# A change to a kernel

A Trainium2 kernel in Tile for eight cores. Each change is traced through the code before it is run; then its result is given, and at the end why.

## The inputs

From the reference program:

~~~python
kernel_name = 'mk_adaln_d1_jaxref_r8_88c12a'
_drawn_inputs = setup_float32
def setup_float32(seed: int=0):
    np.random.seed(seed)
    _w = jnp.asarray
    def _L0_attn_setup():
        import math
        import jax, jax.numpy as jnp
        import numpy as np
        B, T, D = (2, 256, 256)
        NH, NKV = (32, 8)
        HD = D // NH
        key = jax.random.key(0)
        kx, kq, kk, kv, ko = jax.random.split(key, 5)
        s = 1.0 / math.sqrt(D)
        return {'x': jax.random.normal(kx, (B, T, D), dtype=jnp.float32), 'wq': jax.random.normal(kq, (D, NH * HD), dtype=jnp.float32) * s, 'wk': jax.random.normal(kk, (D, NKV * HD), dtype=jnp.float32) * s, 'wv': jax.random.normal(kv, (D, NKV * HD), dtype=jnp.float32) * s, 'wo': jax.random.normal(ko, (NH * HD, D), dtype=jnp.float32) * s}
    _L0_attn_in = _L0_attn_setup()
    def _L0_ffn_setup():
        import jax, jax.numpy as jnp
        import numpy as np
        TOP_K = 4
        key = jax.random.key(0)
        ks = jax.random.split(key, 8)
        B, S, D, E, H, HS = (2, 256, 256, 16, 128, 512)
        scaled = lambda k, shape, fan: jax.random.normal(k, shape, jnp.float32) * fan ** (-0.5)
        return {'x': jax.random.normal(ks[0], (B, S, D), jnp.float32), 'w_router': scaled(ks[1], (D, E), D), 'we1': scaled(ks[2], (E, D, H), D), 'we3': scaled(ks[3], (E, D, H), D), 'we2': scaled(ks[4], (E, H, D), H), 'ws1': scaled(ks[5], (D, HS), D), 'ws3': scaled(ks[6], (D, HS), D), 'ws2': scaled(ks[7], (HS, D), HS)}
    _L0_ffn_in = _L0_ffn_setup()
    _L0_c = _w((lambda *s: np.random.randn(*s).astype(np.float32) * 0.05)(2, 256))
    _L0_wmod = _w((lambda *s: np.random.randn(*s).astype(np.float32) * 0.05)(256, 6 * 256) * 256 ** (-0.5))
    _d = {'L0_attn_x': _L0_attn_in['x'], 'L0_attn_wq': _L0_attn_in['wq'], 'L0_attn_wk': _L0_attn_in['wk'], 'L0_attn_wv': _L0_attn_in['wv'], 'L0_attn_wo': _L0_attn_in['wo'], 'L0_ffn_w_router': _L0_ffn_in['w_router'], 'L0_ffn_we1': _L0_ffn_in['we1'], 'L0_ffn_we3': _L0_ffn_in['we3'], 'L0_ffn_we2': _L0_ffn_in['we2'], 'L0_ffn_ws1': _L0_ffn_in['ws1'], 'L0_ffn_ws3': _L0_ffn_in['ws3'], 'L0_ffn_ws2': _L0_ffn_in['ws2'], 'L0_c': _L0_c, 'L0_wmod': _L0_wmod}
    _x0 = _d['L0_attn_x']
    _d['L0_attn_x'] = jax.random.normal(jax.random.fold_in(jax.random.key(0), 1), (2, 1024, 256), dtype=_x0.dtype)
    del _x0
    return _d
def setup_float32(seed=0):
    import zlib
    import numpy as np
    out = dict(_drawn_inputs(seed))
    spreads = {}
    factors = {}
    for name, (base, spread) in spreads.items():
        noise = np.random.default_rng([zlib.crc32(name.encode()), seed]).standard_normal(out[name].shape)
        drawn = base * np.exp(spread * noise) if base else spread * noise
        out[name] = jnp.asarray(drawn.astype(out[name].dtype))
    for name, factor in factors.items():
        out[name] = (out[name] * factor).astype(out[name].dtype)
    return out
def setup_inputs():
    return {k: jnp.asarray(v).astype(jnp.bfloat16) for k, v in setup_float32(0).items()}
~~~

## The kernel

This version passes the check below.

~~~python
import concourse.bass as bass
from concourse import mybir
from concourse.libnrt import (
    PhysicalAddress,
    get_dma_mask_from_physical,
    logical_to_physical_core_id,
)
BF = mybir.dt.bfloat16
F32 = mybir.dt.float32
ACT = mybir.ActivationFunctionType
ALU = mybir.AluOpType
AX = mybir.AxisListType
ENG = mybir.EngineType
ALL8 = ("core_a", "core_b", "hbm")
QUAD = ("core_b", "hbm")
EPS = 1e-5
LIMIT = 0.0
def input_shard_spec():
    return {
        "L0_attn_x": ("core_a", None, None),
        "L0_c": ("core_a", None),
        "L0_attn_wq": (None, QUAD),
        "L0_attn_wk": (None, QUAD),
        "L0_attn_wv": (None, QUAD),
    }
def core_plan(arm):
    me = arm.logical
    base = me - me % 8
    phys = [
        logical_to_physical_core_id(base + r, arm.node_id_4, trn_type="TRN2")
        for r in range(8)
    ]
    masks = [get_dma_mask_from_physical(phys[me % 8], p) for p in phys]
    return me % 8, phys, masks
def pick(mask, n, taken=0):
    free = [e for e in range(16) if (mask & ~taken) >> e & 1]
    assert len(free) >= n
    return sum(1 << e for e in free[:n])
CHUNKS = [[(0, 1, 2, 3)], [(4, 5)], [(6, 7)]]
def kernel(tc, ins, outs):
    nc = tc.nc
    x_d = ins["L0_attn_x"]
    out_d = outs[0]
    V, S, G, T, SY = nc.vector, nc.scalar, nc.gpsimd, nc.tensor, nc.sync
    n_of = [sum(32 * len(g) for g in c) for c in CHUNKS]
    where = {}
    for ci, c in enumerate(CHUNKS):
        off = 0
        for g in c:
            for qi in g:
                where[qi] = (ci, g, off)
            off += 32 * len(g)
    with (
        tc.sbuf_pool(name="const", bufs=1) as cp,
        tc.sbuf_pool(name="work", bufs=2) as wp,
        tc.tile_pool(name="dram", bufs=1, space=bass.MemoryType.DRAM) as dp,
        tc.psum_pool(name="ps_s", bufs=2) as ps_s,
        tc.psum_pool(name="ps_o", bufs=1) as ps_o,
        tc.psum_pool(name="ps_m", bufs=3) as ps_m,
    ):
        yall = [cp.tile([n, 4, 64], BF, name=f"yall{i}") for i, n in enumerate(n_of)]
        gath = [cp.tile([n, 8, 256], BF, name=f"gath{i}") for i, n in enumerate(n_of)]
        def mt(shape, dt, name):
            return ps_m.tile(shape, dt, name=name, tag="m")
        xsb = cp.tile([128, 8, 256], BF, name="xsb")
        xt = x_d[0].rearrange("(t p) d -> p t d", p=128)
        ccol = cp.tile([128, 2], BF, name="ccol")
        wqr = cp.tile([128, 2, 64], BF, name="wqr")
        wkr = cp.tile([128, 2, 16], BF, name="wkr")
        wv = cp.tile([128, 2, 16], BF, name="wv")
        wmods = [cp.tile([128, 2, 256 * m], BF, name=f"wmod{i}") for i, m in enumerate((2, 4))]
        wmv = ins["L0_wmod"].rearrange("(p k) c -> p k c", k=2)
        SY.dma_start(out=xsb[:, 0:1, :], in_=xt[:, 0:1, :])
        S.dma_start(out=ccol[:], in_=ins["L0_c"].rearrange("o (p k) -> (o p) k", k=2))
        SY.dma_start(out=wqr[:], in_=ins["L0_attn_wq"].rearrange("(p k) c -> p k c", k=2))
        S.dma_start(out=wkr[:], in_=ins["L0_attn_wk"].rearrange("(p k) c -> p k c", k=2))
        SY.dma_start(out=wmods[0][:], in_=wmv[:, :, 0:512])
        SY.dma_start(out=xsb[:, 1:2, :], in_=xt[:, 1:2, :])
        SY.dma_start(out=wv[:], in_=ins["L0_attn_wv"].rearrange("(p k) c -> p k c", k=2))
        SY.dma_start(out=xsb[:, 2:4, :], in_=xt[:, 2:4, :])
        SY.dma_start(out=xsb[:, 4:8, :], in_=xt[:, 4:8, :])
        pid = SY.partition_id()
        rq = pid % 4
        wo = cp.tile([128, 2, 256], BF, name="wo")
        wr = cp.tile([128, 2, 16], BF, name="wr")
        w1 = cp.tile([128, 16, 2, 128], BF, name="w1")
        w3 = cp.tile([128, 16, 2, 128], BF, name="w3")
        w2 = cp.tile([128, 16, 256], BF, name="w2")
        s1 = cp.tile([128, 2, 512], BF, name="s1")
        s3 = cp.tile([128, 2, 512], BF, name="s3")
        s2 = cp.tile([128, 4, 256], BF, name="s2")
        SY.dma_start(out=wmods[1][:], in_=wmv[:, :, 512:1536])
        SY.dma_start(out=wo[:], in_=ins["L0_attn_wo"].rearrange("(p k) c -> p k c", k=2))
        SY.dma_start(out=wr[:], in_=ins["L0_ffn_w_router"].rearrange("(p k) c -> p k c", k=2))
        SY.dma_start(out=s1[:], in_=ins["L0_ffn_ws1"].rearrange("(p k) c -> p k c", k=2))
        SY.dma_start(out=s3[:], in_=ins["L0_ffn_ws3"].rearrange("(p k) c -> p k c", k=2))
        xres = []
        for ci, c in enumerate(CHUNKS):
            t = cp.tile([n_of[ci], 256], BF, name=f"xres{ci}")
            off = 0
            for g in c:
                L = 32 * len(g)
                xv = x_d[0, 128 * g[0] : 128 * g[0] + 4 * L, :].rearrange("(r i) d -> r i d", r=4)
                SY.dma_start(out=t[off : off + L, :], in_=xv[bass.ds(rq, 1), :, :].rearrange("o i d -> (o i) d"))
                off += L
            xres.append(t)
        SY.dma_start(out=w1[:], in_=ins["L0_ffn_we1"].rearrange("e (p k) h -> p e k h", k=2))
        SY.dma_start(out=w3[:], in_=ins["L0_ffn_we3"].rearrange("e (p k) h -> p e k h", k=2))
        SY.dma_start(out=s2[:], in_=ins["L0_ffn_ws2"].rearrange("(e p) d -> p e d", p=128))
        SY.dma_start(out=w2[:], in_=ins["L0_ffn_we2"].rearrange("e p d -> p e d"))
        identf = cp.tile([128, 128], F32, name="identf")
        ident = cp.tile([128, 128], BF, name="ident")
        idle = cp.tile([128, 512], BF, name="idle")
        mhalf = cp.tile([128, 2], F32, name="mhalf")
        wqp = cp.tile([128, 2, 2, 128], BF, name="wqp")
        wkp = cp.tile([128, 2, 128], BF, name="wkp")
        vaug = cp.tile([128, 8, 2, 32], BF, name="vaug")
        fold = cp.tile([128, 2, 9], BF, name="fold")
        msk = cp.tile([128, 2], F32, name="msk")
        one = cp.tile([1, 1], F32, name="one")
        def constants():
            V.memset(idle[:], 0.0)
            G.memset(identf[:], 1.0)
            G.affine_select(out=identf[:], in_=identf[:], pattern=[[-1, 128]], compare_op=ALU.is_equal, fill=0.0, base=0, channel_multiplier=1)
            V.memset(mhalf[:], -0.5)
            V.memset(wqp[:], 0.0)
            V.memset(wkp[:], 0.0)
            G.memset(vaug[:], 0.0)
            G.memset(vaug[:, :, :, 8:9], 1.0)
            G.memset(one[:], 1.0)
            V.tensor_copy(ident[:], identf[:])
            iz = identf[:].rearrange("p (g t z) -> p t g z", g=2, t=2)
            for t in range(2):
                V.reduce_sum(msk[:, t : t + 1], iz[:, t], axis=AX.XY)
            iw = ident[:].rearrange("p (t g z) -> p t g z", g=2, z=32)
            V.tensor_tensor(fold[:], iw[:, 0, :, 0:9], iw[:, 1, :, 0:9], op=ALU.add)
        def pad_weights():
            for sg, z0 in ((1.0, 0), (-1.0, 16)):
                for kk in range(2):
                    V.tensor_scalar_mul(
                        wqp[:, kk].rearrange("p j (r z) -> p r j z", z=32)[:, :, :, z0 : z0 + 8],
                        wqr[:, kk, :].rearrange("p (r j d) -> p r j d", r=4, j=2), sg)
                    V.tensor_scalar_mul(
                        wkp[:, kk, :].rearrange("p (g t z) -> p g t z", g=2, t=2)[:, :, :, z0 : z0 + 8],
                        wkr[:, kk, :].rearrange("p (g d) -> p g d", g=2).unsqueeze(2).broadcast_to([128, 2, 2, 8]), sg)
        th_c = cp.tile([128, 2], F32, name="th_c")
        sc = cp.tile([128, 2], F32, name="sc")
        sch = cp.tile([128, 2], F32, name="sch")
        sc_hi = cp.tile([128, 2], BF, name="sc_hi")
        sc_lo = cp.tile([128, 2], BF, name="sc_lo")
        def silu_c():
            S.activation(th_c[:], ccol[:], ACT.Tanh, scale=0.5)
            V.scalar_tensor_tensor(sc[:], th_c[:], 1.0, ccol[:], op0=ALU.add, op1=ALU.mult)
            V.tensor_scalar_mul(sch[:], sc[:], 0.5)
            V.tensor_copy(sc_hi[:], sch[:])
        def mod_part(sec):
            return wmods[0][:, :, 256 * sec : 256 * sec + 256] if sec < 2 else wmods[1][:, :, 256 * sec - 512 : 256 * sec - 256]
        def vecs(secs, name):
            mvp = mt([128, 4], F32, "mvp")
            for m, sec in enumerate(secs):
                wsec = mod_part(sec).rearrange("p k (c l) -> p k l c", l=2)
                for l in range(2):
                    for k in range(2):
                        T.matmul(mvp[:, 2 * m + l : 2 * m + l + 1], lhsT=wsec[:, k, l, :], rhs=sc_hi[:, k : k + 1], start=(k == 0), stop=(k == 1))
            mv = cp.tile([128, 4], F32, name=name)
            V.tensor_copy(mv[:, 0:2], mvp[:, 0:2])
            V.tensor_scalar_add(mv[:, 2:4], mvp[:, 2:4], 1.0)
            return mv
        schb = cp.tile([128, 2, 2, 128], BF, name="schb")
        def gate(sec, name):
            gp = mt([128, 256], F32, "gp")
            n = 0
            for part in range(2):
                for k in range(2):
                    T.matmul(gp[:], lhsT=schb[:, part, k, :], rhs=mod_part(sec)[:, k, :], start=(n == 0), stop=(n == 3))
                    n += 1
            mag = wp.tile([128, 256], F32, name="mag")
            sg = wp.tile([128, 256], F32, name="sg")
            o = cp.tile([128, 256], F32, name=name)
            S.activation(mag[:], gp[:], ACT.Abs, scale=2.0)
            V.tensor_scalar(sg[:], gp[:], 0.0, 0.5, op0=ALU.is_ge, op1=ALU.subtract)
            V.scalar_tensor_tensor(o[:], mag[:], 0.5, sg[:], op0=ALU.max, op1=ALU.mult)
            return o
        qt = cp.tile([128, 8, 2, 128], BF, name="qt")
        kt = cp.tile([128, 2, 1024], BF, name="kt")
        blocks = [(0,), (1,), (2, 3), (4, 5), (6, 7)]
        stq = cp.tile([128, 5], F32, name="stq")
        stk = cp.tile([128, 5], F32, name="stk")
        def pre(bi):
            tiles = blocks[bi]
            L = len(tiles)
            t0, n = tiles[0], 128 * L
            tok = slice(128 * t0, 128 * t0 + n)
            mvs = wp.tile([128, 2, 2], F32, name="mvs")
            for i, t in enumerate(tiles):
                st = wp.tile([128, 6], F32, name="st")
                V.bn_stats(st[:], xsb[:, t, :])
                V.bn_aggr(mvs[:, i, :], st[:])
            ve = wp.tile([128, 2], F32, name="ve")
            rstd = wp.tile([128, 2], F32, name="rstd")
            V.tensor_scalar_add(ve[:, :L], mvs[:, :L, 1], EPS)
            G.tensor_tensor(rstd[:, :L], ve[:, :L], mhalf[:, :L], op=ALU.pow)
            yield
            xn = wp.tile([128, 2, 256], BF, name="xn")
            for i, t in enumerate(tiles):
                V.tensor_scalar(xn[:, i, :], xsb[:, t, :], mvs[:, i, 0:1], rstd[:, i : i + 1], op0=ALU.subtract, op1=ALU.mult)
            yield
            hp = mt([128, 2, 256], BF, "hp")
            for i in range(L):
                xv = xn[:, i, :].rearrange("p (c k) -> p k c", k=2)
                for k in range(2):
                    T.transpose(hp[:, k, 128 * i : 128 * i + 128], xv[:, k, :], ident[:])
            ht = wp.tile([128, 2, 256], BF, name="ht")
            for k in range(2):
                if bi in (1, 2):
                    S.activation(ht[:, k, :n], hp[:, k, :n], ACT.Identity, bias=mva[:, k : k + 1], scale=mva[:, 2 + k : 3 + k])
                else:
                    V.tensor_scalar(ht[:, k, :n], hp[:, k, :n], mva[:, 2 + k : 3 + k], mva[:, k : k + 1], op0=ALU.mult, op1=ALU.add)
            yield
            kp = mt([128, 512], F32, "kp")
            if bi:
                spin(kp[:])
            for k in range(2):
                T.matmul(kp[:, :n], lhsT=wkp[:, k, :], rhs=ht[:, k, :n], start=(k == 0), stop=(k == 1))
            V.tensor_scalar(kt[:, 0, tok], kp[:, :n], msk[:, 0:1], -1.0e30, op0=ALU.mult, op1=ALU.max, accum_out=stk[:, bi : bi + 1])
            if bi == 0:
                V.tensor_scalar_mul(kt[:, 1, tok], kp[:, :n], msk[:, 1:2])
            else:
                S.activation(kt[:, 1, tok], kp[:, :n], ACT.Copy, scale=msk[:, 1:2])
            qp = mt([128, 2, 256], F32, "qp")
            for j in range(2):
                for k in range(2):
                    T.matmul(qp[:, j, :n], lhsT=wqp[:, k, j, :], rhs=ht[:, k, :n], start=(k == 0), stop=(k == 1))
            V.tensor_scalar(qt[:, t0 : t0 + L].rearrange("p t j q -> p j t q"), qp[:, :, :n].rearrange("p j (t q) -> p j t q", q=128), 0.0, -1.0e30, op0=ALU.add, op1=ALU.max, accum_out=stq[:, bi : bi + 1])
            vp = mt([128, 2, 2, 8], F32, "vp")
            for i in range(L):
                for k in range(2):
                    T.matmul(vp[:, i, :, :], lhsT=ht[:, k, 128 * i : 128 * i + 128], rhs=wv[:, k, :], start=(k == 0), stop=(k == 1))
            V.tensor_copy(vaug[:, t0 : t0 + L, :, 0:8], vp[:, :L])
            yield
        scale = 0.5 * 8.0 ** -0.5
        def spin(out):
            T.matmul(out, lhsT=idle[:, :128], rhs=idle[:], start=True, stop=True)
        def scores(qi, c, fill, p=None):
            sp = ps_s.tile([128, 2, 512], F32, name="sp")
            if fill:
                spin(sp[:, 0, :])
            for t in range(2):
                for g in range(2):
                    T.matmul(
                        sp[:, g, 256 * t : 256 * t + 256].rearrange("p (j q) -> p j q", j=2), lhsT=kt[64 * g : 64 * g + 64, t, 128 * c : 128 * c + 128],
                        rhs=qt[64 * g : 64 * g + 64, qi, :, :], start=True, stop=True)
            if p is None:
                p = wp.tile([128, 2, 512], BF, name="p", bufs=6)
            S.activation(p[:], sp[:], ACT.Exp, scale=scale)
            if c == qi:
                pv = p[:].rearrange("p g (j q) -> p (g j) q", q=128)
                G.affine_select(out=pv, in_=pv, pattern=[[0, 8], [1, 128]], compare_op=ALU.is_ge, fill=0.0, base=0, channel_multiplier=-1)
            return p
        def values(op, qi, c, p):
            for g in range(2):
                o = 32 * (2 * (c % 2) + g)
                T.matmul(
                    op[o : o + 32, :], lhsT=vaug[:, c, g, :], rhs=p[:, g, :],
                    start=(c < 2), stop=(c + 2 > qi), skip_group_check=True)
        ybuf = {}
        def finish_q(op, qi):
            rows = 128 if qi else 64
            osb = wp.tile([128, 512], BF, name="osb")
            V.tensor_copy(osb[:rows, :], op[:rows, :])
            return osb, rows
        def make_y(osb, rows, qi, again=False):
            tp = mt([128, 4, 2, 9], F32, "tp")
            for j in range(4):
                T.matmul(tp[:, j, :, :], lhsT=osb[:rows, 128 * j : 128 * j + 128], rhs=fold[:rows, :, :], start=True, stop=True)
            ci, grp, off = where[qi]
            i = grp.index(qi)
            if i == 0 and not again:
                ybuf[grp] = wp.tile([128, len(grp), 64], BF, name=f"y{grp[0]}", bufs=1)
            y = ybuf[grp]
            rec = wp.tile([128, 4, 2, 1], F32, name="rec")
            V.reciprocal(rec[:], tp[:, :, :, 8:9])
            yv = y[:, i, :].rearrange("p (g j d) -> p j g d", g=2, j=4)
            for g in range(2):
                V.tensor_tensor(yv[:, :, g, :], tp[:, :, g, 0:8], rec[:, :, g, :].broadcast_to([128, 4, 8]), op=ALU.mult)
            return i == len(grp) - 1
        def bound():
            mx = wp.tile([128, 2], F32, name="mx")
            V.reduce_max(mx[:, 0:1], stq[:], axis=AX.X)
            V.reduce_max(mx[:, 1:2], stk[:], axis=AX.X)
            bp = mt([1, 2, 128], F32, "bp")
            for i in range(2):
                T.matmul(bp[:, i, :], lhsT=mx[:, i : i + 1], rhs=identf[:], start=True, stop=True)
            bs = wp.tile([1, 2, 128], F32, name="bs")
            V.tensor_copy(bs[:], bp[:])
            am = wp.tile([1, 2, 4, 8], F32, name="am")
            bv = bs[:].rearrange("o i (r s z) -> o i r s z", r=4, s=2)
            V.tensor_tensor(am[:], bv[:, :, :, 0, 0:8], bv[:, :, :, 1, 0:8], op=ALU.max)
            pr = wp.tile([1, 2, 2, 8], F32, name="pr")
            av = am[:].rearrange("o i (g t) d -> o i g t d", t=2)
            for t in range(2):
                V.tensor_tensor(pr[:, t], av[:, 0, :, t, :], av[:, 1, :, 0, :], op=ALU.mult)
            sm4 = wp.tile([1, 4], F32, name="sm4")
            V.reduce_sum(sm4[:], pr[:].rearrange("o t g d -> o (t g) d"), axis=AX.X)
            flag = wp.tile([1, 4], mybir.dt.int32, name="flag")
            V.tensor_scalar(flag[:], sm4[:], LIMIT / (2 * scale), 0.0, op0=ALU.is_le, op1=ALU.is_equal)
            any_ = wp.tile([1, 1], mybir.dt.int32, name="any")
            V.reduce_max(any_[:], flag[:], axis=AX.X)
            return any_
        def subtract_max():
            low = wp.tile([128, 128], BF, name="low", bufs=1)
            rm = wp.tile([128, 16, 128], BF, name="rm", bufs=1)
            mxs = wp.tile([128, 8, 8, 8], F32, name="mxs", bufs=1)
            top = wp.tile([128, 8, 2, 2, 2], F32, name="top", bufs=1)
            r8 = wp.tile([128, 2], F32, name="r8", bufs=1)
            G.memset(low[:], 0.0)
            G.affine_select(out=low[:], in_=low[:], pattern=[[-1, 128]], compare_op=ALU.is_ge, fill=-1.0e38, base=0, channel_multiplier=1)
            G.memset(rm[:], 0.0)
            G.memset(mxs[:], -3.0e38)
            for qi in range(8):
                for c in range(qi + 1):
                    sp = ps_s.tile([128, 2, 512], F32, name="sp")
                    for j in range(2):
                        for t in range(2):
                            for g in range(2):
                                T.matmul(
                                    sp[:, g, 256 * j + 128 * t : 256 * j + 128 * t + 128], lhsT=qt[64 * g : 64 * g + 64, qi, j, :],
                                    rhs=kt[64 * g : 64 * g + 64, t, 128 * c : 128 * c + 128], start=(j + t == 0), stop=(c < qi), skip_group_check=True)
                    if c == qi:
                        for g in range(2):
                            T.matmul(sp[:, g, :].rearrange("p (h k) -> p h k", h=4), lhsT=ident[:], rhs=low[:].unsqueeze(1).broadcast_to([128, 4, 128]), start=False, stop=True, skip_group_check=True)
                    V.reduce_max(mxs[:, qi, c, :], sp[:].rearrange("p g (h k) -> p (g h) k", k=128), axis=AX.X)
            V.reduce_max(top[:].rearrange("p q g j t -> p q (g j t)"), mxs[:].rearrange("p q c h -> p q h c"), axis=AX.X)
            rv = rm[:].rearrange("p (q j) (g t z) -> p g q j t z", j=2, g=2, t=2)
            for g in range(2):
                V.tensor_scalar_mul(rv[:, g, :, :, :, 8], top[:, :, g, :, :], -1.0)
            rp = ps_s.tile([128, 16, 128], BF, name="rp", tag="sp")
            for i in range(16):
                T.transpose(rp[:, i, :], rm[:, i, :], ident[:])
            qf = qt[:].rearrange("p q j n -> p (q j) n")
            V.tensor_tensor(qf, qf, rp[:], op=ALU.add)
            for t in range(2):
                V.reduce_sum(r8[:, t : t + 1], identf[:].rearrange("p (g t z) -> p t g z", g=2, t=2)[:, t, :, 8], axis=AX.X)
                V.tensor_scalar_add(kt[:, t, :], kt[:, t, :], r8[:, t : t + 1])
        def send_y(cc, sem, grp):
            ci, _, off = where[grp[0]]
            y = ybuf[grp]
            L = 32 * len(grp)
            for arm in tc.SwitchCoreId([ENG.Pool], n=256):
                rank, phys, masks = core_plan(arm)
                b4, s = rank - rank % 4, rank % 4
                taken, trs = 0, []
                for r in range(4):
                    m = pick(masks[b4 + r], 4, taken)
                    taken |= m
                    pa = PhysicalAddress.from_phys(phys[b4 + r])
                    lo = L * r % 128
                    trs.append(bass.RemoteDMATransfer(
                        dma_engine_mask=m,
                        srcs=[y[lo : lo + L, L * r // 128, :]],
                        dsts=[bass.Dst(yall[ci][off : off + L, s, :], rid=pa.rid, pnc=pa.pnc, write_sem=sem.sem)],
                    ))
                cc.remote_dma_fused(trs)
        def ffn(cc, ci):
            n = n_of[ci]
            yield
            yield
            cc.wait_inc(ysem[ci], 16 * len(CHUNKS[ci]), acquire=[yall[ci][:]])
            ytp = mt([128, 2, n], BF, "ytp")
            yv = yall[ci][:].rearrange("p s e -> p (s e)").rearrange("p (c k) -> p k c", k=2)
            for k in range(2):
                T.transpose(ytp[:, k, :], yv[:, k, :], ident[:n, :n])
            yt = wp.tile([128, 2, n], BF, name="yt")
            V.tensor_copy(yt[:], ytp[:])
            yield
            ap = mt([n, 256], F32, "ap")
            for k in range(2):
                T.matmul(ap[:], lhsT=yt[:, k, :], rhs=wo[:, k, :], start=(k == 0), stop=(k == 1))
            x1 = wp.tile([n, 256], F32, name="x1")
            V.tensor_tensor(x1[:], ap[:], ga[:n, :], op=ALU.mult)
            V.tensor_tensor(x1[:], x1[:], xres[ci][:], op=ALU.add)
            st = wp.tile([n, 6], F32, name="st2")
            mv2 = wp.tile([n, 2], F32, name="mv2")
            V.bn_stats(st[:], x1[:])
            V.bn_aggr(mv2[:], st[:])
            ve = wp.tile([n, 1], F32, name="ve2")
            rstd = wp.tile([n, 1], F32, name="rstd2")
            V.tensor_scalar_add(ve[:], mv2[:, 1:2], EPS)
            G.tensor_tensor(rstd[:], ve[:], mhalf[:n, 0:1], op=ALU.pow)
            yield
            xn = wp.tile([n, 256], BF, name="xn2")
            V.tensor_scalar(xn[:], x1[:], mv2[:, 0:1], rstd[:], op0=ALU.subtract, op1=ALU.mult)
            yield
            hp = mt([128, 2, n], BF, "hp2")
            xv = xn[:].rearrange("p (c k) -> p k c", k=2)
            for k in range(2):
                T.transpose(hp[:, k, :], xv[:, k, :], ident[:n, :n])
            ht = wp.tile([128, 2, n], BF, name="ht2")
            for k in range(2):
                V.tensor_scalar(ht[:, k, :], hp[:, k, :], mvb[:, 2 + k : 3 + k], mvb[:, k : k + 1], op0=ALU.mult, op1=ALU.add)
            yield "hold"
            lp = mt([n, 16], F32, "lp")
            for k in range(2):
                T.matmul(lp[:], lhsT=ht[:, k, :], rhs=wr[:, k, :], start=(k == 0), stop=(k == 1))
            last = ci == len(CHUNKS) - 1
            cbs = wp.tile([128, 16, n], BF, name="cbs")
            m = 256 // n
            groups = [list(range(e, e + m)) for e in list(range(16, 20, m)) + list(range(0, 16, m))]
            gg = wp.tile([128, 20, n], BF, name="gg")
            cw = wp.tile([n, 16], BF, name="cw")
            def router():
                lg = wp.tile([n, 16], F32, name="lg")
                V.tensor_copy(lg[:], lp[:])
                m8 = wp.tile([n, 8], F32, name="m8")
                V.max(m8[:], lg[:])
                nm = wp.tile([n, 1], F32, name="nm")
                V.tensor_scalar_mul(nm[:], m8[:, 0:1], -1.0)
                ex = wp.tile([n, 16], F32, name="ex")
                S.activation(ex[:], lg[:], ACT.Exp, bias=nm[:])
                em = wp.tile([n, 16], F32, name="em")
                sm = wp.tile([n, 1], F32, name="sm")
                V.scalar_tensor_tensor(em[:], lg[:], m8[:, 3:4], ex[:], op0=ALU.is_ge, op1=ALU.mult, accum_out=sm[:])
                rs = wp.tile([n, 1], F32, name="rs")
                V.reciprocal(rs[:], sm[:])
                V.tensor_scalar(cw[:], em[:], rs[:], 0.4, op0=ALU.mult, op1=ALU.mult)
            def spread():
                if last:
                    for h in range(2):
                        cb = mt([128, 8, n], F32, "cb")
                        for e in range(8):
                            T.matmul(cb[:, e, :], lhsT=cw[:, 8 * h + e : 8 * h + e + 1].broadcast_to([n, 128]), rhs=ident[:n, :n], start=True, stop=True)
                        S.copy(cbs[:, 8 * h : 8 * h + 8, :], cb[:])
                else:
                    cp_ = mt([16, n], BF, "cwp")
                    T.transpose(cp_[:], cw[:], ident[:n, :n])
                    cwt = wp.tile([16, n], BF, name="cwt")
                    V.tensor_copy(cwt[:], cp_[:])
                    cd = dp.tile([16, n], BF, name=f"cd{ci}")
                    SY.dma_start(out=cd[:], in_=cwt[:])
                    SY.dma_start(out=cbs[:], in_=cd[:].partition_broadcast(128))
            def products(grp):
                ab = mt([128, 2, 256], F32, "ab")
                for x, (we, ws) in enumerate(((w1, s1), (w3, s3))):
                    for i, e in enumerate(grp):
                        for k in range(2):
                            lw = we[:, e, k, :] if e < 16 else ws[:, k, 128 * (e - 16) : 128 * (e - 16) + 128]
                            T.matmul(ab[:, x, i * n : i * n + n], lhsT=lw, rhs=ht[:, k, :], start=(k == 0), stop=(k == 1))
                return ab
            def gated(grp, ab):
                th = wp.tile([128, 256], F32, name="th", bufs=3)
                S.activation(th[:], ab[:, 0, :], ACT.Tanh, scale=0.5)
                u = wp.tile([128, 256], F32, name="u", bufs=3)
                V.scalar_tensor_tensor(u[:], th[:], 1.0, ab[:, 0, :], op0=ALU.add, op1=ALU.mult)
                go = gg[:, grp[0] : grp[0] + m, :].rearrange("p e n -> p (e n)")
                if grp[0] >= 16:
                    V.scalar_tensor_tensor(go, u[:], 0.1, ab[:, 1, :], op0=ALU.mult, op1=ALU.mult)
                else:
                    V.tensor_tensor(go, u[:], ab[:, 1, :], op=ALU.mult)
            def weigh(e0, e1):
                V.tensor_tensor(gg[:, e0:e1, :], gg[:, e0:e1, :], cbs[:, e0:e1, :], op=ALU.mult)
            prev = None
            for gi in range(len(groups) + 1):
                if gi < len(groups):
                    ab = products(groups[gi])
                    if gi == 0:
                        router()
                if prev:
                    gated(*prev)
                    if last and prev[0][0] < 16:
                        weigh(prev[0][0], prev[0][0] + m)
                    elif prev[0][-1] in (7, 15):
                        weigh(prev[0][-1] - 7, prev[0][-1] + 1)
                prev = (groups[gi], ab) if gi < len(groups) else None
                yield
                if gi == 0:
                    spread()
            xo = wp.tile([n, 256], BF, name="xo")
            order = list(range(16, 20)) + list(range(16))
            if n == 128:
                acc = mt([n, 256], F32, "moe")
                for i, e in enumerate(order):
                    rw = w2[:, e, :] if e < 16 else s2[:, e - 16, :]
                    T.matmul(acc[:], lhsT=gg[:, e, :], rhs=rw, start=(i == 0), stop=(i == 19))
                    if i % 4 == 3 and i < 19:
                        yield
                t2 = wp.tile([n, 256], F32, name="t2f")
                V.tensor_tensor(t2[:], acc[:], gb[:], op=ALU.mult)
                V.tensor_tensor(xo[:], t2[:], x1[:], op=ALU.add)
            else:
                acc = mt([128, 2, n], F32, "moet")
                for h in range(2):
                    for i, e in enumerate(order):
                        rw = w2[:, e, 128 * h : 128 * h + 128] if e < 16 else s2[:, e - 16, 128 * h : 128 * h + 128]
                        T.matmul(acc[:, h, :], lhsT=rw, rhs=gg[:, e, :], start=(i == 0), stop=(i == 19))
                    if h == 0:
                        yield
                t2 = wp.tile([128, 2, n], BF, name="t2")
                for h in range(2):
                    S.activation(t2[:, h, :], acc[:, h, :], ACT.Copy, scale=gbc[:, h : h + 1])
                fp = mt([n, 256], BF, "fp")
                for h in range(2):
                    T.transpose(fp[:, 128 * h : 128 * h + 128], t2[:, h, :], ident[:])
                V.tensor_tensor(xo[:], fp[:], x1[:], op=ALU.add)
            send_out(cc, osem[ci], ci, xo)
            store(cc, osem[ci], ci)
        def send_out(cc, sem, ci, xo):
            for arm in tc.SwitchCoreId([ENG.Pool], n=256):
                rank, phys, masks = core_plan(arm)
                pa = PhysicalAddress.from_phys(phys[0])
                cc.remote_dma_fused([bass.RemoteDMATransfer(
                    dma_engine_mask=pick(masks[0], 8),
                    srcs=[xo[:]],
                    dsts=[bass.Dst(gath[ci][:, rank, :], rid=pa.rid, pnc=pa.pnc, write_sem=sem.sem)],
                )])
        def store(cc, sem, ci):
            for arm in tc.SwitchCoreId([ENG.Pool, ENG.SP], n=256):
                rank, phys, masks = core_plan(arm)
                if rank == 0:
                    cc.wait_inc(sem, 64, acquire=[gath[ci][:]])
                    off = 0
                    for g in CHUNKS[ci]:
                        L = 32 * len(g)
                        for b in range(2):
                            ov = out_d[b, 128 * g[0] : 128 * g[0] + 4 * L, :].rearrange("(s i) d -> i s d", s=4)
                            SY.dma_start(out=ov, in_=gath[ci][off : off + L, 4 * b : 4 * b + 4, :])
                        off += L
        with tc.collective(
            replica_groups=[list(range(8))],
            shared_outs=[t[:] for t in yall + gath],
            sems=2 * len(CHUNKS),
        ) as cc:
            ysem, osem = cc.sems[: len(CHUNKS)], cc.sems[len(CHUNKS) :]
            pres = [pre(bi) for bi in range(len(blocks))]
            with tc.manual_schedule(engines={ENG.PE, ENG.Activation, ENG.DVE, ENG.Pool}):
                constants()
                next(pres[0])
                dm = mt([128, 512], F32, "dm")
                for _ in range(10):
                    spin(dm[:])
                silu_c()
                pad_weights()
                next(pres[0])
                mva = vecs((0, 1), "mva")
                next(pres[0])
                next(pres[1])
                next(pres[0])
                next(pres[1])
                next(pres[1])
                next(pres[2])
            with tc.manual_schedule(engines={ENG.PE, ENG.Activation}):
                def prep():
                    nonlocal ga, gb, mvb, gbc, unsafe
                    next(pres[1])
                    next(pres[2])
                    yield
                    next(pres[2])
                    next(pres[3])
                    yield
                    next(pres[2])
                    next(pres[3])
                    V.tensor_copy(schb[:, 0, :, :], sc_hi[:].unsqueeze(2).broadcast_to([128, 2, 128]))
                    V.tensor_tensor(sc_lo[:], sch[:], sc_hi[:], op=ALU.subtract)
                    V.tensor_copy(schb[:, 1, :, :], sc_lo[:].unsqueeze(2).broadcast_to([128, 2, 128]))
                    yield
                    next(pres[3])
                    next(pres[4])
                    yield
                    next(pres[3])
                    next(pres[4])
                    yield
                    next(pres[4])
                    yield
                    next(pres[4])
                    yield
                    unsafe = bound()
                    yield
                    mvb = vecs((3, 4), "mvb")
                    yield
                    ga = gate(2, "ga")
                    yield
                    gb = gate(5, "gb")
                    yield
                    gbp = mt([128, 2], F32, "gbp")
                    for h in range(2):
                        T.matmul(gbp[:, h : h + 1], lhsT=gb[0:1, 128 * h : 128 * h + 128], rhs=one[:], start=True, stop=True)
                    gbc = cp.tile([128, 2], F32, name="gbc")
                    V.tensor_copy(gbc[:], gbp[:])
                    prep_busy[0] = False
                ga = gb = mvb = gbc = unsafe = None
                bg = [prep()]
                units = [(qi, c) for qi in range(8) for c in range(qi + 1)]
                ops = {}
                pend, todo = [], []
                def flush():
                    qi = pend[0][0]
                    batch = [w for w in pend if w[0] == qi][:2]
                    if len(batch) < 2 and batch[0][1] != qi:
                        return
                    del pend[: len(batch)]
                    for _, c, p in batch:
                        if c == 0:
                            ops[qi] = ps_o.tile([128, 512], F32, name="op")
                        values(ops[qi], qi, c, p)
                    if c == qi:
                        todo.append((qi, finish_q(ops[qi], qi)))
                def guard(live):
                    assert not [qi for qi in ops if qi > 3] and all(q > 3 for q, _, _ in live)
                    flag = nc.values_load(unsafe[0:1, 0:1], engines=(ENG.PE, ENG.Activation, ENG.DVE, ENG.Pool))
                    with tc.If(flag != 0, preferred_fallthrough_block=False):
                        subtract_max()
                        for qi in range(4):
                            op = ps_o.tile([128, 512], F32, name="op")
                            for c in range(qi + 1):
                                values(op, qi, c, scores(qi, c, False))
                            make_y(*finish_q(op, qi), qi, again=True)
                        for qi, c, p in live:
                            scores(qi, c, False, p)
                def after(live=None):
                    while todo:
                        qi, (osb, rows) = todo.pop(0)
                        if make_y(osb, rows, qi):
                            ci, grp, off = where[qi]
                            if ci == 0:
                                guard(pend + [live])
                            send_y(cc, ysem[ci], grp)
                            if grp == CHUNKS[ci][-1]:
                                bg.append(ffn(cc, ci))
                held, prep_busy = [], [True]
                def background():
                    for b in bg[:2]:
                        if b is not bg[0] and b in held:
                            continue
                        step = next(b, "end")
                        if step == "end":
                            bg.remove(b)
                        elif step == "hold":
                            held.append(b)
                for qi, c in units:
                    p = scores(qi, c, not (bg and (bg[0] in held or prep_busy[0])))
                    after((qi, c, p))
                    if len(pend) >= 2:
                        flush()
                    pend.append((qi, c, p))
                    background()
                while pend:
                    flush()
                    after()
                while bg:
                    background()
~~~

## The check

Each version is built for the chip and then run in the instruction-level simulator with its race detector on. The run must end, and the outputs must be finite and agree with the reference within bounds. A version can fail by a data race, a semaphore race, a deadlock, NaN or inf, wrong values, a read of memory that it has not written, or a refusal by the build. The simulator fills memory that was never written with NaN and refuses most reads of bytes that still belong to an earlier tile. Tile gives a tile its slot at its first write; tiles of one tag take their slots in the order in which the code first writes them, while other ready work may be reordered; a deadlock over slots is found when the kernel is built.

## Change 1, to the kernel above

~~~diff
--- before.py
+++ after.py
@@ -118,6 +118,7 @@
         fold = cp.tile([128, 2, 9], BF, name="fold")
         msk = cp.tile([128, 2], F32, name="msk")
         one = cp.tile([1, 1], F32, name="one")
+        low = cp.tile([128, 128], F32, name="low")
         def constants():
             V.memset(idle[:], 0.0)
             G.memset(identf[:], 1.0)
@@ -128,6 +129,8 @@
             G.memset(vaug[:], 0.0)
             G.memset(vaug[:, :, :, 8:9], 1.0)
             G.memset(one[:], 1.0)
+            G.memset(low[:], 0.0)
+            G.affine_select(out=low[:], in_=low[:], pattern=[[-1, 128]], compare_op=ALU.is_ge, fill=-1.0e38, base=0, channel_multiplier=1)
             V.tensor_copy(ident[:], identf[:])
             iz = identf[:].rearrange("p (g t z) -> p t g z", g=2, t=2)
             for t in range(2):
@@ -308,32 +311,27 @@
             V.reduce_max(any_[:], flag[:], axis=AX.X)
             return any_
         def subtract_max():
-            low = wp.tile([128, 128], BF, name="low", bufs=1)
             rm = wp.tile([128, 16, 128], BF, name="rm", bufs=1)
-            mxs = wp.tile([128, 8, 8, 8], F32, name="mxs", bufs=1)
-            top = wp.tile([128, 8, 2, 2, 2], F32, name="top", bufs=1)
+            mxs = wp.tile([128, 8, 2, 4, 2], F32, name="mxs", bufs=1)
+            top = wp.tile([128, 8, 4, 2], F32, name="top", bufs=1)
             r8 = wp.tile([128, 2], F32, name="r8", bufs=1)
-            G.memset(low[:], 0.0)
-            G.affine_select(out=low[:], in_=low[:], pattern=[[-1, 128]], compare_op=ALU.is_ge, fill=-1.0e38, base=0, channel_multiplier=1)
-            G.memset(rm[:], 0.0)
-            G.memset(mxs[:], -3.0e38)
+            V.memset(rm[:], 0.0)
+            V.memset(mxs[:], -3.0e38)
             for qi in range(8):
-                for c in range(qi + 1):
-                    sp = ps_s.tile([128, 2, 512], F32, name="sp")
-                    for j in range(2):
-                        for t in range(2):
-                            for g in range(2):
-                                T.matmul(
-                                    sp[:, g, 256 * j + 128 * t : 256 * j + 128 * t + 128], lhsT=qt[64 * g : 64 * g + 64, qi, j, :],
-                                    rhs=kt[64 * g : 64 * g + 64, t, 128 * c : 128 * c + 128], start=(j + t == 0), stop=(c < qi), skip_group_check=True)
-                    if c == qi:
+                for lo in range(0, qi + 1, 4):
+                    n = 128 * (min(lo + 4, qi + 1) - lo)
+                    for i in range(4):
+                        j, t = i // 2, i % 2
+                        sp = ps_s.tile([128, 2, 512], F32, name="sp")
                         for g in range(2):
-                            T.matmul(sp[:, g, :].rearrange("p (h k) -> p h k", h=4), lhsT=ident[:], rhs=low[:].unsqueeze(1).broadcast_to([128, 4, 128]), start=False, stop=True, skip_group_check=True)
-                    V.reduce_max(mxs[:, qi, c, :], sp[:].rearrange("p g (h k) -> p (g h) k", k=128), axis=AX.X)
-            V.reduce_max(top[:].rearrange("p q g j t -> p q (g j t)"), mxs[:].rearrange("p q c h -> p q h c"), axis=AX.X)
+                            T.matmul(sp[:, g, :n], lhsT=qt[64 * g : 64 * g + 64, qi, j, :], rhs=kt[64 * g : 64 * g + 64, t, 128 * lo : 128 * lo + n], start=True, stop=True)
+                        if lo + 4 > qi:
+                            V.tensor_tensor(sp[:, :, n - 128 : n], sp[:, :, n - 128 : n], low[:].unsqueeze(1).broadcast_to([128, 2, 128]), op=ALU.add)
+                        V.reduce_max(mxs[:, qi, lo // 4, i, :], sp[:, :, :n], axis=AX.X)
+            V.tensor_tensor(top[:], mxs[:, :, 0], mxs[:, :, 1], op=ALU.max)
             rv = rm[:].rearrange("p (q j) (g t z) -> p g q j t z", j=2, g=2, t=2)
             for g in range(2):
-                V.tensor_scalar_mul(rv[:, g, :, :, :, 8], top[:, :, g, :, :], -1.0)
+                V.tensor_scalar_mul(rv[:, g, :, :, :, 8], top[:, :, :, g].rearrange("p q (j t) -> p q j t", j=2), -1.0)
             rp = ps_s.tile([128, 16, 128], BF, name="rp", tag="sp")
             for i in range(16):
                 T.transpose(rp[:, i, :], rm[:, i, :], ident[:])
@@ -576,6 +574,12 @@
                     yield
                     mvb = vecs((3, 4), "mvb")
                     yield
+                    assert not [qi for qi, _, _ in pend if qi > 3]
+                    flag = nc.values_load(unsafe[0:1, 0:1], engines=(ENG.PE, ENG.DVE))
+                    with tc.If(flag == 0, preferred_fallthrough_block=False) as safe:
+                        pass
+                    with safe.Else():
+                        subtract_max()
                     ga = gate(2, "ga")
                     yield
                     gb = gate(5, "gb")
@@ -603,25 +607,24 @@
                         values(ops[qi], qi, c, p)
                     if c == qi:
                         todo.append((qi, finish_q(ops[qi], qi)))
-                def guard(live):
-                    assert not [qi for qi in ops if qi > 3] and all(q > 3 for q, _, _ in live)
+                def again():
                     flag = nc.values_load(unsafe[0:1, 0:1], engines=(ENG.PE, ENG.Activation, ENG.DVE, ENG.Pool))
-                    with tc.If(flag != 0, preferred_fallthrough_block=False):
-                        subtract_max()
+                    with tc.If(flag == 0, preferred_fallthrough_block=False) as safe:
+                        pass
+                    with safe.Else():
                         for qi in range(4):
                             op = ps_o.tile([128, 512], F32, name="op")
                             for c in range(qi + 1):
-                                values(op, qi, c, scores(qi, c, False))
+                                pg = wp.tile([128, 2, 512], BF, name="pg")
+                                values(op, qi, c, scores(qi, c, False, pg))
                             make_y(*finish_q(op, qi), qi, again=True)
-                        for qi, c, p in live:
-                            scores(qi, c, False, p)
-                def after(live=None):
+                def after():
                     while todo:
                         qi, (osb, rows) = todo.pop(0)
                         if make_y(osb, rows, qi):
                             ci, grp, off = where[qi]
                             if ci == 0:
-                                guard(pend + [live])
+                                again()
                             send_y(cc, ysem[ci], grp)
                             if grp == CHUNKS[ci][-1]:
                                 bg.append(ffn(cc, ci))
@@ -637,7 +640,7 @@
                             held.append(b)
                 for qi, c in units:
                     p = scores(qi, c, not (bg and (bg[0] in held or prep_busy[0])))
-                    after((qi, c, p))
+                    after()
                     if len(pend) >= 2:
                         flush()
                     pend.append((qi, c, p))
~~~

### Trace

1. The diff, in order.
 - Constant `low` [128,128] F32 moves into `cp`; `constants()` gains a Pool memset and an in-place `affine_select` for it.
 - `subtract_max` loses its BF `low`. `mxs` becomes [128,8,2,4,2] and `top` [128,8,4,2]. The memsets go to V, and up to four key blocks share one matmul into `sp` (tag "sp", 2 slots of 2 banks). The mask is a V add in PSUM.
 - `prep()` gains an assert, a flag load on PE and DVE, an empty `If`, and `Else: subtract_max()`.
 - `guard` becomes `again`: flag on four engines, new tag "pg" (2 slots), no recomputation of live `p`.
 - `after` loses its argument.

2. `low`. Its bytes are written by `G.memset(low[:], 0.0)` and then `affine_select` with pattern -1 and multiplier 1. Zero stays where p - k >= 0, and -1.0e38 goes where k > p. In `subtract_max`, `lhsT=qt[...]` puts queries on output partitions and keys on columns, so k > p is the future. The sign is right. The only reader is V, under the same name, after `constants()` has been traced, and Tile orders Pool before DVE. It is F32 in SBUF beside an F32 PSUM operand.

3. Where does `subtract_max` land among the units? Each unit ends with one `background()`, so prep step s runs at unit s-1.
 - Step 1 runs at unit 0. Steps 4 to 7 contain the four `next(pres[4])`. Step 8 is `bound()`, step 9 is `mvb`, and step 10 begins with the assert, at unit 9.
 - The units are (0,0); (1,0),(1,1); (2,0..2); (3,0..3). Unit 9 is (3,3) and unit 10 is (4,0).
 - The fourth `next(pres[4])`, at unit 6, runs the part of `pre` that writes `kt` and `qt`. All projections are therefore traced before `bound`, and `bound` before the load of `unsafe`.

4. `pend` by hand.
 - u0 leaves [(0,0)] and u1 leaves [(0,0),(1,0)]. u2 flushes (0,0); u3 flushes both qi 1 entries and leaves [(2,0)]. u5 flushes (2,0),(2,1) and leaves [(2,2)].
 - u6 leaves [(2,2),(3,0)]. u7 flushes (2,2). u8 flushes (3,0),(3,1) and leaves [(3,2)]. u9 leaves [(3,2),(3,3)].
 - The assert sees only qi 3 and holds.
 - Every score of qi >= 4 is traced after the shift, so no query at 4 or above mixes shifted and unshifted exponentials. This is what makes dropping the `live` loop sound.

5. Can `again` meet a live `op` in the single `ps_o` slot, now that the old assert is gone?
 - u10 flushes (3,2),(3,3); `finish_q` copies the op and `todo` gets qi 3. `pend` becomes [(4,0)].
 - u11 computes (4,1), then `after()` runs `make_y(3)`, whose group is complete, and calls `again()`. `ops[4]` is created only at a later flush, since `flush` follows `after` in the loop.
 - The slot was already read into `osb`. No clash.

6. The new loop. For qi=0: lo=0, n=128, i=0..3 maps to (j,t) = (0,0),(0,1),(1,0),(1,1).
 - For qi=3: n=512, `lo + 4 > qi` holds, and the mask hits columns 384:512, block 3.
 - For qi=4: lo=0 has n=512 and 4 > 4 is false, so no mask; lo=4 has n=128 and the mask hits block 4.
 - For qi=7: lo=4 has n=512 and the mask hits block 7. The masked block is always c = qi.
 - `sp[:, g, :n]` is at most 512 fp32, one 2 KiB bank. Only `:n` is read, so no unwritten column enters the maximum.

7. Bank conflict? g=0 and g=1 use partitions 0:64 and 64:128, which are different row tiles. The Trainium skill's PSUM page says different row tiles may not write one bank at once; here they write `sp[:, 0]` and `sp[:, 1]`, separate banks. Each matmul has `start=True, stop=True`, so no open accumulation is cleared. The V add and V reduce touch the banks after both matmuls, through tracked dependencies, and a slot returns to PE only after the reduce.

8. Are the operands legal? The add has one PSUM input, one SBUF input and an F32 PSUM output; the same page allows VectorE one PSUM input and 4-byte writes. In and out share the same pattern exactly. `rp` is [128,16,128] BF, 4096 bytes, the size of `sp`; V reads it as bf16 and writes `qt` in SBUF.

9. Do the maxima reach the right rows? `mxs[:, qi, lo // 4, i, :]` takes two values, one per g. For qi < 4 the second half keeps -3.0e38 from the memset, and the elementwise max drops it. Every row has its diagonal key, so `top` is finite. `top[:, :, :, g]` split as (j t) agrees with i = 2j + t, and the target `rv[:, g, :, :, :, 8]` has order q, j, t. The transposes then put -max at row (g,t,8), and `kt[:, t]` gets 1 only there. Columns 8 of each 32-wide block of `wqp` and `wkp` are zero, since only 0:8 and 16:24 are filled.

10. Is the branch taken? `flag` is (sm4 <= 0) == 0, so it is 1 for a positive bound. The `Else` will normally run on every core. The block uses only T and V, which matches `engines=(ENG.PE, ENG.DVE)`; no Pool or Activation instruction is left in `subtract_max`. `again` uses T, S, V and, on the diagonal, G: all four are loaded. `Else` directly follows its `If`. The empty `If` body is plain; how the builder treats it is not printed.

11. Slots across the branch. The first `sp` in the block needs a slot whose reader is the `Exp` of an earlier score. That Activation work is traced earlier, is outside the branch and does not depend on it. So PE waits on something that can finish. `rm`, `mxs`, `top` and `r8` have one slot and one use each.
 - `again` uses "pg": four queries, ten tiles, two slots, each released by the `values` matmuls that follow its `Exp`. The live `p` tiles (4,0) and (4,1) stay in their own tag.

12. Order against older readers. `scores(3,3)` reads `qt` and `kt` on PE before DVE adds in place; Tile tracks that write-after-read. The pending qi 3 products use old `p`; they give a finite y, and `again` then recomputes qi 0..3 from shifted tensors and overwrites it before `send_y`. The parameter `again` in `make_y` shadows the function only locally.

13. Space: +512 for `low`, +4096 for "pg", -256 and -1536 for the old `low` and `mxs`. Growth is under 3 KiB; the large constants and work tiles come to well below the roughly 208 KiB usable.

14. Weighing. No fault was found on the printed lines. The riskiest new access is the in-place rewrite of `qt` and `kt` in the middle of prep; it is closed by unit 9 being (3,3), with `again` redoing qi 0..3. What remains uncertain is the builder's handling of a two-engine branch with an empty arm inside a PE/Activation manual schedule. The forecast is a pass.

Verdict before the run: it passes the check (chance of passing: 82 in 100).

### Result

The version passed the check.

## Why change 1 passed

A near version deadlocked:

~~~text
concourse.bass_interp.DeadlockException: Deadlock detected!
Tile p_908 (needed by I-901, BassTileConditionalBlock from kernel.py::612) is waiting for a slot of tag 'p' (without tag= or offset=, a tile's tag is its name) of pool 'work' (bufs=6); only 2 of that tag's slots are held (by p_860, p_884), but this control-flow block can't start until as many are free as its body uses.
If the tiles on a line above must be live at the same time, raise bufs= for their tag or give some of them another tag.
Core 0, ins I-1044, BassTileSwitchBlock from kernel.py::347 deadlocked waiting for instruction I-993, InstTensorTensor from kernel.py::288 to complete in instruction I-1044
[cut]
~~~

From that version to this one:

~~~diff
--- before.py
+++ after.py
@@ -616,5 +616,6 @@
                             op = ps_o.tile([128, 512], F32, name="op")
                             for c in range(qi + 1):
-                                values(op, qi, c, scores(qi, c, False))
+                                pg = wp.tile([128, 2, 512], BF, name="pg")
+                                values(op, qi, c, scores(qi, c, False, pg))
                             make_y(*finish_q(op, qi), qi, again=True)
                 def after():
~~~

The riskiest place is the `Else` body of `again()`, which is traced at unit (4,1). At that point (4,0) is in `pend` and (4,1) has just been scored. Both `p` tiles must outlive the block, because only later `values` calls read them.

The near version called `scores(qi, c, False)` there, so its ten scores took tiles of tag `p`, which has `bufs=6`. The message states the rule: "this control-flow block can't start until as many are free as its body uses". It reports two slots held, by `p_860` and `p_884`, likely (4,0) and (4,1). Four were free, which by the message is fewer than the body uses, and the two held slots are released only by `values` calls after the block. The build found the cycle, and the `send_y` switch likely stood behind a `make_y` multiply.

Here `pg = wp.tile([128, 2, 512], BF, name="pg")` gives the body its own tag, with the pool's two slots. No tile outside the block holds one, and each is freed by the `values` matmuls that read it.

The kernel before the change also made the call without `pg`, inside `guard`, with the same two tiles live, and passed. A visible difference is that its body wrote those tiles through `scores(qi, c, False, p)`. That this protected it is likely at most; no printed line settles it.

On a chip. No chip run of this version is shown, and a pass in the simulator leaves that open.

The trace in hindsight. The forecast was right. Step 11 decides it: "The live `p` tiles (4,0) and (4,1) stay in their own tag" is the point the near version breaks. It rested on release order, without the rule in the message that the near version's block can't start until as many slots of tag `p` are free as its body uses, so the reason is incomplete.

Steps 3 to 5 recount correctly: the assert meets (3,2) and (3,3), and `again()` meets (4,0) and (4,1) before `ops[4]` exists. Step 13's sum is +2816 bytes per partition.

Step 10's doubt about the empty `If` arm, and step 14's about the two-engine branch, are settled for the build by the pass. Step 13's total was an estimate.

To carry over. When code moves into a runtime branch, count for each pool tag the slots its body's new tiles use and the slots held by tiles that stay live across the branch and that its body does not use; per the message, the branch starts only when enough are free.
